# A change to a kernel

A Trainium2 kernel in raw Bass. Each change is traced through the code before it is run; then its result is given, and at the end why.

## The inputs

From the reference program:

~~~python
kernel_name = 'mk_prb_d1_jaxref_r4_607e33'
_drawn_inputs = setup_inputs
def setup_inputs(seed: int=0):
    np.random.seed(seed)
    _w = jnp.asarray
    def _L0_attn_setup():
        import jax, jax.numpy as jnp
        import numpy as np
        EMBED_DIM = 256
        NUM_HEADS = 16
        HEAD_DIM = EMBED_DIM // NUM_HEADS
        SCALING = HEAD_DIM ** (-0.5)
        key = jax.random.key(seed)
        k1, k2, k3, k4, k5 = jax.random.split(key, 5)
        B, S, E, H = (2, 512, EMBED_DIM, NUM_HEADS)
        x = jax.random.normal(k1, (B, S, E), dtype=jnp.float32)
        W_A = jax.random.normal(k2, (H, E), dtype=jnp.float32) * E ** (-0.5)
        W_V = jax.random.normal(k3, (E, E), dtype=jnp.float32) * E ** (-0.5)
        W_O = jax.random.normal(k4, (E, E), dtype=jnp.float32) * E ** (-0.5)
        b_O = jax.random.normal(k5, (E,), dtype=jnp.float32) * 0.01
        return {'x': x, 'W_A': W_A, 'W_V': W_V, 'W_O': W_O, 'b_O': b_O}
    _L0_attn_in = _L0_attn_setup()
    def _L0_ffn_setup():
        import jax, jax.numpy as jnp
        import numpy as np
        B, S, D, E, K = (4, 512, 256, 8, 2)
        H = 4 * D
        key = jax.random.key(seed)
        k0, k1, k2, k3 = jax.random.split(key, 4)
        x = jax.random.normal(k0, (B, S, D), dtype=jnp.float32)
        router_w = jax.random.normal(k1, (E, D), dtype=jnp.float32) * 0.02
        w1 = jax.random.normal(k2, (E, H, D), dtype=jnp.float32) * 0.02
        w2 = jax.random.normal(k3, (E, D, H), dtype=jnp.float32) * 0.02
        return {'x': x, 'router_w': router_w, 'w1': w1, 'w2': w2}
    _L0_ffn_in = _L0_ffn_setup()
    _d = {'L0_attn_x': _L0_attn_in['x'], 'L0_attn_W_A': _L0_attn_in['W_A'], 'L0_attn_W_V': _L0_attn_in['W_V'], 'L0_attn_W_O': _L0_attn_in['W_O'], 'L0_attn_b_O': _L0_attn_in['b_O'], 'L0_ffn_router_w': _L0_ffn_in['router_w'], 'L0_ffn_w1': _L0_ffn_in['w1'], 'L0_ffn_w2': _L0_ffn_in['w2']}
    _x0 = _d['L0_attn_x']
    _d['L0_attn_x'] = jax.random.normal(jax.random.fold_in(jax.random.key(seed), 1), (4, 1024, 256), dtype=_x0.dtype)
    del _x0
    return _d
def setup_inputs(seed=0):
    import zlib
    import numpy as np
    out = dict(_drawn_inputs(seed))
    spreads = {}
    factors = {'L0_attn_W_A': 2.862, 'L0_attn_b_O': 5.825}
    for name, (base, spread) in spreads.items():
        noise = np.random.default_rng([zlib.crc32(name.encode()), seed]).standard_normal(out[name].shape)
        drawn = base * np.exp(spread * noise) if base else spread * noise
        out[name] = jnp.asarray(drawn.astype(out[name].dtype))
    for name, factor in factors.items():
        out[name] = (out[name] * factor).astype(out[name].dtype)
    return out
~~~

## The kernel

This version passes the check below. Parts that the changes do not touch are left out, as marked.

~~~python
import itertools
from contextlib import ExitStack
import concourse.bass as bass
from concourse import mybir
F32 = mybir.dt.float32
F16 = mybir.dt.float16
BF16 = mybir.dt.bfloat16
I32 = mybir.dt.int32
U32 = mybir.dt.uint32
U16 = mybir.dt.uint16
ALU = mybir.AluOpType
ACT = mybir.ActivationFunctionType
AX = mybir.AxisListType
P = 128
B, S, D = 4, 1024, 256
NH, HD = 16, 16
NE, H = 8, 1024
TOK = B * S
NT = TOK // P
NJ = S // P
KD = D // P
KH = H // P
NP = 32
TS = 256
NTILE = (2 * TOK) // TS + NE - 1
NCOL = NTILE * TS // P
ROW = 2 * D + 2 * NE
PADROWS = 2 * P
NZ = S + P
HG = NH // NJ
NU = B * NJ
SH = 6
LATE = NU - NJ
MAYBE = 2 * TOK // TS
PC = 2
PIECE = 1024
NPIECE = NE * 4
PRE = 4
KB = 16
NBLK = 2 * NT // KB
NPAIR = NT // 2
NWARM = 60
BIG = 1e30
SCALE = float(HD) ** -0.5
EPS = 1e-5
C_ID, C_S, C_PAD, C_KEY, C_E = 0, P, P + NTILE, P + NTILE + NCOL, P + NTILE + NCOL + NE
C_F = C_E + NE
C_UT, C_ONE, C_NI = 0, P, 2 * P
C_B = 3 * P
C_TOK, C_IA, C_IR = 0, 4 * NT, 4 * NT + NCOL
C_H = C_IR + P
def build(nc, x, wlz, wvT, woT, b_o, w1T, w2T, const_f, const_b, const_h, zeros, out):
# ... lines 53 to 58 left out
    with ExitStack() as ctx:
        xn_dram = nc.dram_tensor("xn_table", [TOK + PADROWS, ROW], U16).ap()
        z_dram = nc.dram_tensor("z_reversed", [B, NJ, HG, 2, NZ], BF16).ap()
        xn_g = xn_dram[0:TOK, :].rearrange("(b t p) d -> t p b d", p=P, t=NJ)
        xn_w8 = xn_dram[0:TOK, :].rearrange("(b t p) d -> p t b d", p=P, t=NJ)
        cursor = [16512]
        def sb(name, shape, dt, zone=None):
            size = 4 if dt in (F32, I32, U32) else 2
            for n in shape[1:]:
                size *= n
            c = cursor if zone is None else zone
            t = nc.alloc_sbuf_tensor_at(name, shape, dt, offset=c[0])
            c[0] += (size + 31) // 32 * 32
            return t
        w1_at = cursor[0]
        w1s = sb("w1s", [P, NE, 2, KD, H], BF16)
        w2_at = cursor[0]
        w2s = sb("w2s", [P, NE, KH, 2 * D], BF16)
        EXP = 2 * KD * H * 2
# ... lines 78 to 82 left out
        zone = [w2_at + 3 * EXP]
# ... lines 84 to 92 left out
        zone = [cursor[0]]
        vs = sb("v_split", [P, 3, 2, NH, NJ, HD], BF16)
        av = sb("attn_conv", [P, 3, 2, NH * HD, NJ // 2], F32, zone)
        assert zone[0] == cursor[0]
        zone = [cursor[0]]
        at = sb("attn_rows", [P, 4, D], F32, zone)
        y = sb("y", [P, 2, D], F32, zone)
        bo = sb("b_o", [P, D], F32, zone)
        xs = sb("x_sorted", [P, 2, 2, ROW], U16, zone)
        wo = sb("w_o", [P, KD, D], F32, zone)
        xT = sb("xT_split", [P, 2, KD, TS], BF16, zone)
        act = sb("gelu", [P, 2, 2 * TS], F32, zone)
        gh = sb("gelu_hi", [P, KH, TS], BF16, zone)
        gl_at = zone[0]
        gl = sb("gelu_lo", [P, KH, TS], BF16, zone)
        main_end = zone[0]
        zone = [cursor[0]]
        zhl = sb("z_split", [P, 2, NZ], BF16, zone)
        ez = sb("z_exp", [P, S], F32, zone)
        lgz = sb("logits_z", [P, NT, NP], F32, zone)
        prob = sb("prob", [P, NT, NE], F32, zone)
        t8 = sb("route_t8", [P, NT, NE], F32, zone)
        prod = sb("rank_of", [P, NT, 2, NE], F32, [zone[0]])
        q8 = sb("route_q8", [P, NT, NE], F32, zone)
        cnt = sb("route_cnt", [P, NT, NE], F32, zone)
        oh = sb("onehot", [P, NT, 2, NE], F32, zone)
        rank = sb("rank", [P, NE, NT], F32, zone)
        posf = sb("pos_f", [P, NT, 2], F32, zone)
        posi = sb("pos_i", [P, NT, 2], I32, zone)
        c32 = sb("cols32", [P, 4, NT], F32, zone)
        first_e = sb("not_first_expert", [P, NT, NE], BF16, zone)
        first_t = sb("not_first_tile", [P, NE, NT], BF16, zone)
        both = sb("mask", [P, NE, NT], BF16, zone)
        prefix = sb("mask_prefix", [P, NE, NT], BF16, zone)
        assert zone[0] <= gl_at, (zone[0], gl_at)
        zone = [gl_at]
        wcat = sb("w_cat", [P, KD, NP], F32, zone)
        wv = sb("w_v", [P, KD, D], F32, zone)
        cursor[0] = max(main_end, zone[0])
        aoT = sb("attn_outT", [P, 2, KD, P], F32)
        cf = sb("const_f", [P, C_F], F32)
        cb = sb("const_b", [P, C_B], BF16)
        st = sb("stats", [P, NJ, 6], F32)
        mv = sb("mean_var", [P, NT, 2], F32)
        std = sb("std", [P, NT], F32)
        rstd = sb("rstd", [P, NT], F32)
        nmr = sb("minus_mean_rstd", [P, NT], F32)
        zst = sb("z_stats", [P, 4], F32)
        eps = sb("eps", [P, 1], F32)
        warm = sb("warm", [P, 1], F32)
        colA = sb("place_col", [P, 2 * NT, 2], F16)
        colR = sb("place_row", [P, 2 * NT, 2], F16)
        e8 = sb("per_expert", [P, 7, NE], F32)
        e8i = sb("per_expert_i", [P, 3, NE], I32)
        e64 = sb("expert_pairs", [P, 3, NE, NE], F32)
        teoh = sb("tile_onehot", [P, NTILE, NE], F32)
        tef = sb("tile_place_f", [P, NTILE + 1], F32)
        tei = sb("tile_place", [P, NTILE + 1], I32)
        idt = sb("list", [P, NCOL], U32)
        g8 = sb("gate8", [P, 2, NE], F32)
        gate = sb("gate", [P, 2], F32)
        assert cursor[0] <= nc.sbuf_usable_end, (cursor[0], nc.sbuf_usable_end)
        bank = [ctx.enter_context(nc.psum_tensor(f"bank{i}", [P, 512], F32)) for i in range(4)]
        psz = ctx.enter_context(nc.psum_tensor("bank45", [P, 2, 512], F32))
        bank6 = ctx.enter_context(nc.psum_tensor("bank6", [P, 512], F32))
        bank7 = ctx.enter_context(nc.psum_tensor("bank7", [P, 512], F32))
# ... lines 159 to 167 left out
        ident = cf[:, C_ID:C_ID + P]
        def sems(text):
            return [ctx.enter_context(nc.semaphore(n)) for n in text.split()]
        cf_in, cb_in, ch_in, wcat_in, wv_in, wo_in, pads_out, x_out, xn_out, z_out, w8_out = sems(
            "cf_in cb_in ch_in wcat_in wv_in wo_in pads_out x_out xn_out z_out w8_out")
        x_in = sems(" ".join(f"x_in{g}" for g in range(NJ)))
        stage_in = sems(" ".join(f"stage_in{g}" for g in range(PRE + 1)))
        T_in = sems("T_in0 T_in1")
        g_in = sems("g_in0 g_in1")
        acc_out, = sems("acc_out")
        consts_done, zpad_done, stats_done, aggr_done, std_done, rstd_done, coef_done, xn_done = sems(
            "consts_done zpad_done stats_done aggr_done std_done rstd_done coef_done xn_done")
        tp_done, evac_act, evac_dve, lg_done, lgA_done, lgB_done, whi_done, wlo_done = sems(
            "tp_done evac_act evac_dve lg_done lgA_done lgB_done whi_done wlo_done")
        vmm_done, vhi_done, vneg_done, vlo_done = sems("vmm_done vhi_done vneg_done vlo_done")
        ztp_done, zmax_done, zneg_done, zexp_done, zrec_done, zhi_done, zsplit_done = sems(
            "ztp_done zmax_done zneg_done zexp_done zrec_done zhi_done zsplit_done")
        route, rsub_done, route_exp, mask_done, gates_done, cnt_done, order_done = sems(
            "route rsub_done route_exp mask_done gates_done cnt_done order_done")
        cols_done, ohv_done, rows_done, listmm_done, list_done, tiles_done = sems(
            "cols_done ohv_done rows_done listmm_done list_done tiles_done")
        xT_in, hl_hi, hl_done, g1_done, gelu_done, glo_done, g2_done, y_done = sems(
            "xT_in hl_hi hl_done g1_done gelu_done glo_done g2_done y_done")
        g8_done, gate_done, conv_done, aoevac_done, aotp_done, aoT_done, wo_done, at_done = sems(
            "g8_done gate_done conv_done aoevac_done aotp_done aoT_done wo_done at_done")
        def evac_wait(eng, i):
            if i % 4 == 3:
                eng.wait_ge(evac_dve, i // 4 + 1)
            else:
                eng.wait_ge(evac_act, i - i // 4 + 1)
        def w_piece(place, q):
            if q < 2:
                return w1s[:, place, 0, q], w1s[:, place, 1, q], lambda s: s[:, :]
            half = w2s[:, place, (q - 2) * KH // 2:(q - 1) * KH // 2]
            return half[:, :, 0:D], half[:, :, D:2 * D], lambda s: s[:, :].rearrange("p (c d) -> p c d", d=D)
        def v_place(b):
            return vlast if b == B - 1 else vs[:, b]
        def acc_before(n):
            return 2 * n + sum(u % 2 for m in range(n) for u in proj_at(m))
        def conv_at(n):
            if n < 4:
                return [PC + 2 * n, PC + 2 * n + 1]
            return [n + SH] if n + SH < NU else []
        def proj_at(n):
            if n < 4:
                return [0, 1] if n == 3 else []
            late = LATE + 2
            if n < late:
                return [n - 2]
            u = LATE + 2 * (n - late)
            return [u, u + 1] if u < NU else []
        def out_place(u):
            return u % 2 if u >= LATE else 0
        def for_tiles(eng, run):
            def units(n):
                run(n, [divmod(u, NJ) for u in conv_at(n)], [divmod(u, NJ) for u in proj_at(n)])
            for n in range(MAYBE):
                units(n)
            eng.wait_ge(tiles_done, 1)
            used = eng.value_load(tei[0:1, NTILE:NTILE + 1], min_val=2 * TOK // TS, max_val=NTILE)
            for n in range(MAYBE, NTILE):
                with eng.If(used > n):
                    units(n)
        block = ctx.enter_context(nc.Block())
        @block.sync
        def _(sp):
            def x_load(g):
                sp.dma_start(xw[:, B * g:B * (g + 1), :], x_g[g]).then_inc(x_in[g], 16)
            x_load(0)
            sp.dma_start(cf[:, :], const_f).then_inc(cf_in, 16)
            x_load(1)
# ... lines 239 to 241 left out
            sp.dma_start(wv[:, :, :], wvT.rearrange("(k p) n -> p k n", p=P)).then_inc(wv_in, 16)
            sp.dma_start(cb[:, :], const_b).then_inc(cb_in, 16)
            sp.dma_start(ch[:, :], const_h).then_inc(ch_in, 16)
            for g in range(NJ):
                sp.wait_ge(hl_done, B * (g + 1))
                k = B * (g % (NJ // 2))
                sp.dma_start(xn_g[g, :, :, 0:2 * D], xh[2 * g // NJ][:, k:k + B].rearrange("p t l d -> p t (l d)").bitcast(U16)).then_inc(xn_out, 16)
            sp.dma_start(xn_dram[TOK:TOK + PADROWS, :], zeros.bitcast(U16)).then_inc(pads_out, 16)
            sp.dma_start(out[TOK:TOK + PADROWS, :], zeros[:, 0:D]).then_inc(pads_out, 16)
            def load_piece(c):
                e = sp.value_load(e8i[0:1, 2, c // 4:c // 4 + 1], min_val=0, max_val=NE - 1)
                if c > PRE:
                    sp.wait_ge(wlo_done, c)
                _hi, _lo, view = w_piece(c // 4, c % 4)
                src = w1_v[e, c % 4] if c % 4 < 2 else w2_v[e, c % 4 - 2]
                sp.dma_start(view(stage[min(c, PRE)]), src).then_inc(stage_in[min(c, PRE)], 16)
            def toeplitz(u):
                src = z_dram[u // NJ, u % NJ]
                src = bass.AP(src.tensor, src.offset, [[1, P], [NZ, HG * 2], [1, S]])
                sp.dma_start(tz[:, u % 2].rearrange("p h l s -> p (h l) s"), src).then_inc(T_in[u % 2], 16)
            def x_turn(n):
                sp.wait_ge(g_in[n % 2], 32 * (n // 2) + 32)
                if n > 0:
                    sp.wait_ge(g1_done, 4 * n)
                for m in range(2):
                    sp.dma_start(xT[:, :, :, m * P:(m + 1) * P].rearrange("p l k n -> p (l k) n"),
                                 xs[:, n % 2, m, 0:2 * D].bitcast(BF16), transpose=True).then_inc(xT_in, 16)
                if n >= MAYBE:
                    sp.wait_ge(xT_in, 32 * (n + 1))
            sp.wait_ge(order_done, 1)
            for c in range(PRE):
                load_piece(c)
            sp.wait_ge(zsplit_done, 1)
            for b in range(B):
                sp.dma_start(z_dram[b].rearrange("u h l s -> (u h) l s"), zhl[NP * b:NP * b + NH, :, :]
                             ).then_inc(z_out, 16)
            sp.wait_ge(z_out, 16 * B)
            for u in range(2):
                toeplitz(u)
            load_piece(PRE)
            sp.wait_ge(gates_done, 1)
            for j in range(NJ):
                sp.dma_start(xn_w8[:, j, :, 2 * D:ROW], t8[:, B * j:B * (j + 1), :].bitcast(U16)).then_inc(w8_out, 16)
            sp.wait_ge(list_done, 1)
            x_turn(0)
            sp.dma_start(wo[:, :, :], woT.rearrange("(k p) n -> p k n", p=P)).then_inc(wo_in, 16)
            sp.dma_start(bo[:, :], b_o.partition_broadcast(P)).then_inc(wo_in, 16)
            def reload(u):
                if u + 2 < NU:
                    sp.wait_ge(conv_done, u + 1)
                    toeplitz(u + 2)
            for u in range(PC):
                reload(u)
            for n in range(MAYBE):
                if 0 < n and n + PRE < NPIECE:
                    load_piece(n + PRE)
                x_turn(n + 1)
                for u in conv_at(n):
                    reload(u)
            sp.wait_ge(tiles_done, 1)
            used = sp.value_load(tei[0:1, NTILE:NTILE + 1], min_val=2 * TOK // TS, max_val=NTILE)
            for n in range(MAYBE, NTILE - 1):
                with sp.If(used > n):
                    x_turn(n + 1)
        @block.gpsimd
        def _(pool):
            nc.gpsimd.memset(zhl[:, :, S:NZ], 0.0).then_inc(zpad_done, 1)
            def halves(t):
                half = xh[2 * t // NT][:, t % (NT // 2)]
                pool.wait_ge(xn_done, t + 1)
                nc.gpsimd.tensor_copy(half[:, 0, :], xw[:, t, :]).then_inc(hl_hi, 1)
                pool.wait_ge(hl_hi, t + 1)
                nc.gpsimd.tensor_tensor(half[:, 1, :], xw[:, t, :], half[:, 0, :],
                                        ALU.subtract).then_inc(hl_done, 1)
            for t in range(NT):
                halves(t)
                if t >= NT // 2 and t % B == B - 1:
                    pool.wait_ge(x_in[NJ - 1], 16)
                    q = t // B - NJ // 2
                    nc.gpsimd.dma_start(out_b[q], x_cp[q]).then_inc(x_out, 16)
            def gather(n):
                for m in range(2):
                    nc.gpsimd.indirect_dma_start(
                        out=xs[:, n % 2, m, :], out_offset=None, in_=xn_dram[:, :],
                        in_offset=bass.IndirectOffsetOnAxis(ap=idt[:, 2 * n + m:2 * n + m + 1], axis=0),
                    ).then_inc(g_in[n % 2], 16)
            def tile(n, convs, projs):
                ahead = acc_before(n)
                if n + 2 < NTILE:
                    pool.wait_ge(gate_done, n + 1)
                    pool.wait_ge(xT_in, 32 * (n + 1))
                    gather(n + 2)
                if projs and projs[-1][1] % 2 == 1:
                    add_rows(*projs[-1], ahead)
                    ahead = ahead + 1
                for m in range(2):
                    pool.wait_ge(y_done, 2 * n + m + 1)
                    if n == 0:
                        pool.wait_ge(x_out, 16 * B)
                    if m == 0 and n > 0:
                        pool.wait_ge(acc_out, 16 * ahead)
                    nc.gpsimd.indirect_dma_start(
                        out=out[:, :], out_offset=bass.IndirectOffsetOnAxis(
                            ap=idt[:, 2 * n + m:2 * n + m + 1], axis=0),
                        in_=y[:, m, :], in_offset=None, compute_op=ALU.add,
                    ).then_inc(acc_out, 16)
                if n >= MAYBE - 1:
                    pool.wait_ge(acc_out, 16 * acc_before(n + 1))
            def add_rows(b, j, ahead):
                pool.wait_ge(at_done, NJ * b + j + 1)
                pool.wait_ge(acc_out, 16 * ahead)
                k = (j - 1) % 4
                nc.gpsimd.dma_start(out_pair[(NJ // 2) * b + j // 2], at[:, k:k + 2, :],
                                    accum_op=ALU.add).then_inc(acc_out, 16)
            pool.wait_ge(xn_out, 16 * NJ)
            pool.wait_ge(w8_out, 16 * NJ)
            pool.wait_ge(pads_out, 32)
            pool.wait_ge(z_out, 16 * B)
            pool.wait_ge(list_done, 1)
            gather(0)
            gather(1)
            for_tiles(pool, tile)
        @block.scalar
        def _(a):
            def std_of(g):
                a.wait_ge(aggr_done, B * (g + 1))
                nc.scalar.activation(std[:, B * g:B * (g + 1)], mv[:, B * g:B * (g + 1), 1], ACT.Sqrt,
                                     bias=eps[:, :]).then_inc(std_done, 1)
            def norm(t):
                if t % B == 0:
                    a.wait_ge(coef_done, t // B + 1)
                nc.scalar.activation(xw[:, t, :], xw[:, t, :], ACT.Identity, bias=nmr[:, t:t + 1],
                                     scale=rstd[:, t:t + 1]).then_inc(xn_done, 1)
            def turned_in(i):
                if i % 4 == 3:
                    return
                a.wait_ge(tp_done, i + 1)
                nc.scalar.activation(xnT[:, i, :], ps_t[i % 4][:, :], ACT.Copy).then_inc(evac_act, 1)
            def v_hi(i):
                a.wait_ge(vmm_done, i + 1)
                b, j = i // 4, 2 * (i % 4)
                nc.scalar.activation(v_place(b)[:, 0, :, j:j + 2, :].rearrange("p h j d -> p j h d"),
                                     ps_v[i].rearrange("p (j h d) -> p j h d", j=2, h=NH),
                                     ACT.Copy).then_inc(vhi_done, 1)
            def v_lo(i):
                a.wait_ge(vneg_done, i + 1)
                b, j = i // 4, 2 * (i % 4)
                nc.scalar.activation(v_place(b)[:, 1, :, j:j + 2, :].rearrange("p h j d -> p j h d"),
                                     ps_v[i].rearrange("p (j h d) -> p j h d", j=2, h=NH),
                                     ACT.Copy).then_inc(vlo_done, 1)
            def split_hi(n, place, q):
                hi, _lo, view = w_piece(place, q)
                if n < 0:
                    a.wait_ge(stage_in[n + PRE], 16)
                    s = stage[n + PRE]
                else:
                    a.wait_ge(stage_in[PRE], 16 * (n + 1))
                    s = stage[PRE]
                nc.scalar.activation(hi, view(s), ACT.Copy).then_inc(whi_done, 1)
            def evacuate(u, b, j):
                a.wait_ge(conv_done, u + 1)
                dst = av[:, b % (B - 1), :, HG * HD * j:HG * HD * (j + 1), :].rearrange("p f c i -> p f i c")
                nc.scalar.activation(dst, ps_c.rearrange("p (f i) c -> p f i c", f=2),
                                     ACT.Copy).then_inc(aoevac_done, 1)
# ... lines 406 to 422 left out
            for i in range(NPAIR):
# ... lines 424 to 426 left out
                if i == 1:
                    a.wait_ge(rsub_done, 1)
                    nc.scalar.activation(prob[:, :, :], prob[:, :, :], ACT.Exp).then_inc(route_exp, 1)
                if i == 5:
                    a.wait_ge(zneg_done, 1)
# ... lines 432 to 446 left out
            def turned(b, j):
                a.wait_ge(aotp_done, NJ * b + j + 1)
                o = out_place(NJ * b + j)
                nc.scalar.activation(aoT[:, o, :, ::-1], ps_ot[o].rearrange("p (k n) -> p k n", k=KD),
                                     ACT.Copy).then_inc(aoT_done, 1)
            def tile(n, convs, projs):
                for q in range(4):
                    a.wait_ge(g1_done, 4 * n + q + 1)
                    if n > 0 or q >= 2:
                        a.wait_ge(glo_done, 4 * n + q - 1)
                    nc.scalar.activation(act[:, q % 2, :], ps_h[q][:, :], ACT.Gelu)
                    nc.scalar.activation(gh[:, 2 * q:2 * q + 2, :].rearrange("p c n -> p (c n)"), ps_h[q][:, :],
                                         ACT.Gelu).then_inc(gelu_done, 1)
                if len(convs) == 2:
                    evacuate(NJ * convs[0][0] + convs[0][1], *convs[0])
                if projs:
                    turned(*projs[0])
                if convs:
                    evacuate(NJ * convs[-1][0] + convs[-1][1], *convs[-1])
                if len(projs) == 2:
                    turned(*projs[1])
                if n + PRE < NPIECE:
                    split_hi(n, *divmod(n + PRE, 4))
# ... lines 470 to 473 left out
        def _(pe):
            def turn(i):
                pe.wait_ge(xn_done, 2 * i + 2)
                if i >= 4:
                    evac_wait(pe, i - 4)
                for t in range(2):
                    for k in range(KD):
                        ins = nc.tensor.transpose(ps_t[i % 4][:, (2 * t + k) * P:(2 * t + k + 1) * P],
                                                  xw[:, 2 * i + t, k * P:(k + 1) * P], ident)
                ins.then_inc(tp_done, 1)
            def logits(i):
                evac_wait(pe, i)
                for t in (2 * i, 2 * i + 1):
                    to = ps_lg[t // (NT // 2)][:, t % (NT // 2) * NP:(t % (NT // 2) + 1) * NP]
                    for k in range(KD):
                        ins = nc.tensor.matmul(to, xnT[:, i, (2 * (t % 2) + k) * P:(2 * (t % 2) + k + 1) * P],
                                               wcat[:, k, :], start=(k == 0), stop=(k == KD - 1),
                                               skip_group_check=True)
                    ins.then_inc(lg_done, 1)
            def values(i):
                b, j = i // 4, 2 * (i % 4)
                if i >= 4:
                    pe.wait_ge(vlo_done, i - 3 if i < NPAIR - 2 else i - 2)
                for h in range(2):
                    t = B * (j + h) + b
                    for k in range(KD):
                        ins = nc.tensor.matmul(ps_v[i][:, h * D:(h + 1) * D],
                                               xnT[:, t // 2, (2 * (t % 2) + k) * P:(2 * (t % 2) + k + 1) * P],
                                               wv[:, k, :], start=(h + k == 0), stop=False,
                                               skip_group_check=True)
                ins.then_inc(vmm_done, 1)
            def minus_hi(i):
                b, j = i // 4, 2 * (i % 4)
                pe.wait_ge(vhi_done, i + 1)
                nc.tensor.matmul(ps_v[i].rearrange("p (j h d) -> p j h d", j=2, h=NH), cb[:, C_NI:C_NI + P],
                                 v_place(b)[:, 0, :, j:j + 2, :].rearrange("p h j d -> p j h d"),
                                 start=False, stop=True, skip_group_check=True).then_inc(vneg_done, 1)
            def z_turn():
                pe.wait_ge(lgA_done, 1)
                pe.wait_ge(lgB_done, 1)
                for j in range(NJ):
                    ins = nc.tensor.transpose(psz[:, j // 4, (j % 4) * P:(j % 4 + 1) * P],
                                              lgz[:, B * j:B * (j + 1), :].rearrange("p b n -> p (b n)"), ident)
                ins.then_inc(ztp_done, 1)
            def counts():
                pe.wait_ge(mask_done, 1)
                nc.tensor.matmul(ps_cnt[:, 0:NE], cb[:, C_ONE:C_ONE + P], prefix[:, :, NT - 1],
                                 start=True, stop=True, skip_group_check=True)
                nc.tensor.matmul(ps_cnt[:, NE:2 * NE], cb[:, C_UT:C_UT + P], prefix[:, :, NT - 1],
                                 start=True, stop=True, skip_group_check=True).then_inc(cnt_done, 1)
            def list_block(u):
                pe.wait_ge(rows_done, u + 1)
                pe.wait_ge(ohv_done, u + 1)
                for k in range(KB):
                    ins = nc.tensor.matmul(ps_list, ohr[:, u % 2, k], ohv[:, u % 2, k],
                                           start=(u == 0 and k == 0), stop=(u == NBLK - 1 and k == KB - 1),
                                           skip_group_check=True)
                ins.then_inc(listmm_done, 1)
            def busy():
                pe.wait_ge(consts_done, 5)
                for _ in range(NWARM):
                    nc.tensor.matmul(psz[:, 0, 0:D], first_t[:, :, :].rearrange("p e t -> p (e t)")[:, 0:P],
                                     first_e[:, :, :].rearrange("p t e -> p (t e)"), start=True, stop=True,
                                     skip_group_check=True)
# ... lines 538 to 562 left out
            def convolve(u, b, j):
# ... lines 564 to 566 left out
                for h in range(HG):
                    for k in range(NJ):
                        for tl, vl in ((0, 0), (0, 1), (1, 0)):
                            v = v_place(b)[:, vl, HG * j + h, 0:NJ - k, :]
                            ins = nc.tensor.matmul(ps_c[:, k:NJ, h * HD:(h + 1) * HD],
# ... lines 572 to 574 left out
                                                   stop=(k == NJ - 1 and tl == 1), skip_group_check=True)
                ins.then_inc(conv_done, 1)
            def turn_out(b, j):
                if j == 0:
                    pe.wait_ge(aoevac_done, NJ * b + NJ)
                u = NJ * b + j
                if u > 0:
                    pe.wait_ge(at_done, u if u <= LATE else u - 1)
                for c in range(KD):
                    ins = nc.tensor.transpose(ps_ot[out_place(u)][:, c * P:(c + 1) * P],
                                              av[:, b % (B - 1), j // 4, c * P:(c + 1) * P, j % 4], ident)
                ins.then_inc(aotp_done, 1)
            def project_out(b, j):
                pe.wait_ge(aoT_done, NJ * b + j + 1)
                o = out_place(NJ * b + j)
                for c in range(KD):
                    ins = nc.tensor.matmul(ps_o[o], aoT[:, o, c, :], wo[:, c, :], start=(c == 0), stop=(c == KD - 1))
                ins.then_inc(wo_done, 1)
            def tile(n, convs, projs):
                e = pe.value_load(tei[0:1, n:n + 1], min_val=0, max_val=NE - 1)
                pe.wait_ge(xT_in, 32 * (n + 1))
                split = 4 * (n // 4)
                if n < NPIECE:
                    pe.wait_ge(wlo_done, split + 2)
                for q in range(4):
                    if q == 3:
                        pe.wait_ge(gelu_done, 4 * n + 1)
                    elif n > 0:
                        pe.wait_ge(gelu_done, 4 * n if q == 0 else 4 * n + q - 3)
                    for c in (2 * q, 2 * q + 1):
                        o = ps_h[q][:, (c % 2) * TS:(c % 2 + 1) * TS]
                        for k in range(KD):
                            for wl, xl in ((0, 0), (0, 1), (1, 0)):
                                ins = nc.tensor.matmul(o, w1s[:, e, wl, k, c * P:(c + 1) * P], xT[:, xl, k, :],
                                                       start=(k == 0 and wl + xl == 0),
                                                       stop=(k == KD - 1 and wl == 1))
                    ins.then_inc(g1_done, 1)
                if len(convs) == 2:
                    convolve(NJ * convs[0][0] + convs[0][1], *convs[0])
                if n == 3:
                    pe.wait_ge(wo_in, 32)
                if projs:
                    turn_out(*projs[0])
                if convs:
                    convolve(NJ * convs[-1][0] + convs[-1][1], *convs[-1])
                if projs and convs:
                    project_out(*projs[0])
                if len(projs) == 2:
                    turn_out(*projs[1])
                if n < NPIECE:
                    pe.wait_ge(wlo_done, split + 4)
                for m in range(2):
                    if n > 0:
                        pe.wait_ge(y_done, 2 * n + m - 1)
                    for c in range(KH):
                        if m == 0 and c % 2 == 0:
                            pe.wait_ge(glo_done, 4 * n + c // 2 + 1)
                        hi, lo = gh[:, c, m * P:(m + 1) * P], gl[:, c, m * P:(m + 1) * P]
                        nc.tensor.matmul(ps_y[m], hi, w2s[:, e, c, D:2 * D], start=(c == 0), stop=False)
                        nc.tensor.matmul(ps_y[m], hi, w2s[:, e, c, 0:D], start=False, stop=False)
                        ins = nc.tensor.matmul(ps_y[m], lo, w2s[:, e, c, 0:D], start=False, stop=(c == KH - 1))
                    ins.then_inc(g2_done, 1)
                    if m == 0:
                        for p in projs[1:] if convs else projs:
                            project_out(*p)
# ... lines 640 to 645 left out
        def _(v):
# ... lines 647 to 650 left out
            nc.vector.memset(first_t[:, :, 0:1], 0.0).then_inc(consts_done, 1)
            def stats(t):
                if t % B == 0:
                    v.wait_ge(x_in[t // B], 16)
                nc.vector.bn_stats(st[:, t % NJ, :], xw[:, t, :]).then_inc(stats_done, 1)
            def aggr(t):
                v.wait_ge(stats_done, t + 1)
                nc.vector.bn_aggr(mv[:, t, :], st[:, t % NJ, :]).then_inc(aggr_done, 1)
            def coefs(g):
                lo, hi = B * g, B * (g + 1)
                v.wait_ge(std_done, g + 1)
                nc.vector.reciprocal(rstd[:, lo:hi], std[:, lo:hi]).then_inc(rstd_done, 1)
                v.wait_ge(rstd_done, g + 1)
                nc.vector.scalar_tensor_tensor(nmr[:, lo:hi], mv[:, lo:hi, 0], -1.0, rstd[:, lo:hi],
                                               ALU.mult, ALU.mult).then_inc(coef_done, 1)
            def turned_in(i):
                v.wait_ge(tp_done, i + 1)
                nc.vector.tensor_copy(xnT[:, i, :], ps_t[i % 4][:, :]).then_inc(evac_dve, 1)
# ... lines 669 to 682 left out
            done = [0]
            def step(ins):
                done[0] += 1
                ins.then_inc(route, 1)
                v.wait_ge(route, done[0])
            def wide(col):
                return col.unsqueeze(2).to_broadcast([P, NT, NE])
            v.wait_ge(lgA_done, 1)
# ... lines 691 to 694 left out
            def flat(z):
                return z[:, :, :].rearrange("p a b -> p (a b)")
            left = lg
            for i in range(2):
                step(nc.vector.tensor_reduce(c[i], left, AX.X, ALU.max))
                step(nc.vector.tensor_tensor(q8[:, :, :], left, wide(c[i]), ALU.is_equal))
                if i == 0:
                    nc.vector.tensor_tensor(prob[:, :, :], lg, wide(c[0]), ALU.subtract).then_inc(rsub_done, 1)
                step(nc.vector.tensor_tensor_scan(flat(cnt), flat(first_e), flat(q8), 0.0, ALU.mult, ALU.add))
                step(nc.vector.scalar_tensor_tensor(oh[:, :, i, :], cnt[:, :, :], 1.0, q8[:, :, :],
                                                    ALU.is_equal, ALU.mult))
                if i == 0:
                    step(nc.vector.scalar_tensor_tensor(t8[:, :, :], oh[:, :, 0, :], -BIG, lg, ALU.mult, ALU.add))
                    left = t8[:, :, :]
            both_te = both[:, :, :].rearrange("p e t -> p t e")
            step(nc.vector.tensor_tensor(both[:, :, :], oh[:, :, 0, :].rearrange("p t e -> p e t"),
                                         oh[:, :, 1, :].rearrange("p t e -> p e t"), ALU.add))
            nc.vector.tensor_tensor_scan(flat(prefix), flat(first_t), flat(both), 0.0, ALU.mult,
                                         ALU.add).then_inc(mask_done, 1)
            v.wait_ge(ztp_done, 1)
            nc.vector.tensor_reduce(zst[:, 0:1], psz[:, :, :].rearrange("p a n -> p (a n)"), AX.X,
                                    ALU.max).then_inc(zmax_done, 1)
            v.wait_ge(zmax_done, 1)
            nc.vector.tensor_scalar(zst[:, 1:2], zst[:, 0:1], -SCALE, None, ALU.mult).then_inc(zneg_done, 1)
            v.wait_ge(cnt_done, 1)
            e = [e8[:, i, :] for i in range(7)]
            key, before, held_by = (e64[:, i, :, :] for i in range(3))
            step(nc.vector.tensor_scalar(e8i[:, 0, :], ps_cnt[:, 0:NE], float(TS - 1), None, ALU.add))
            step(nc.vector.tensor_scalar(e8i[:, 1, :], e8i[:, 0, :], 8, None, ALU.arith_shift_right))
            step(nc.vector.tensor_copy(e[0], e8i[:, 1, :]))
            step(nc.vector.scalar_tensor_tensor(e[1], ps_cnt[:, 0:NE], float(NE), cf[:, C_KEY:C_KEY + NE],
                                                ALU.mult, ALU.add))
            step(nc.vector.tensor_tensor(before, e[1].unsqueeze(1).to_broadcast([P, NE, NE]),
                                         e[1].unsqueeze(2).to_broadcast([P, NE, NE]), ALU.is_gt))
            step(nc.vector.tensor_tensor(held_by, before, e[0].unsqueeze(1).to_broadcast([P, NE, NE]), ALU.mult))
            step(nc.vector.tensor_reduce(e[2], held_by, AX.X, ALU.add))
            step(nc.vector.scalar_tensor_tensor(e[3], e[2], float(TS), ps_cnt[:, NE:2 * NE], ALU.mult, ALU.add))
# ... lines 732 to 751 left out
            v.wait_ge(zexp_done, 1)
            nc.vector.reciprocal(zst[:, 3:4], zst[:, 2:3]).then_inc(zrec_done, 1)
            v.wait_ge(ch_in, 16)
            v.wait_ge(hl_done, NT)
            tok = ch[:, C_TOK:C_TOK + 4 * NT].rearrange("p (k h) -> p k h", h=2)
            def pairs(rows):
                return rows.rearrange("p k (c h) -> p k c h", h=2)
            def iota(at, n):
                return pairs(ch[:, at:at + n].unsqueeze(1).to_broadcast([P, KB, n]))
            def per_row(col, n):
                return col.unsqueeze(2).to_broadcast([P, KB, n // 2, 2])
            def one_hots(u):
                if u >= 2:
                    v.wait_ge(listmm_done, u - 1)
                k = slice(KB * u, KB * (u + 1))
                nc.vector.tensor_tensor(pairs(oha[:, u % 2]), iota(C_IA, NCOL), per_row(colA[:, k], NCOL),
                                        ALU.is_equal).then_inc(cols_done, 1)
                nc.vector.tensor_tensor(pairs(ohr[:, u % 2]), iota(C_IR, P), per_row(colR[:, k], P),
                                        ALU.is_equal).then_inc(rows_done, 1)
                v.wait_ge(cols_done, u + 1)
                nc.vector.tensor_tensor(pairs(ohv[:, u % 2]), pairs(oha[:, u % 2]), per_row(tok[:, k], NCOL),
                                        ALU.mult).then_inc(ohv_done, 1)
            for u in range(NBLK):
                one_hots(u)
                if u == 1:
                    v.wait_ge(zhi_done, 1)
                    nc.vector.scalar_tensor_tensor(zhl[:, 1, 0:S], ez[:, :], zst[:, 3:4], zhl[:, 0, 0:S],
                                                   ALU.mult, ALU.subtract).then_inc(zsplit_done, 1)
            v.wait_ge(route_exp, 1)
            step(nc.vector.tensor_reduce(c[2], prob[:, :, :], AX.X, ALU.add))
            step(nc.vector.reciprocal(c[3], c[2]))
            step(nc.vector.tensor_tensor(t8[:, :, :], both_te, prob[:, :, :], ALU.mult))
            nc.vector.tensor_tensor(t8[:, :, :], t8[:, :, :], wide(c[3]), ALU.mult).then_inc(gates_done, 1)
            v.wait_ge(listmm_done, NBLK)
            pad = cf[:, C_PAD:C_PAD + NCOL]
            step(nc.vector.scalar_tensor_tensor(idf[:, 0, :], ps_list, 0.0, pad, ALU.is_equal, ALU.mult))
            step(nc.vector.scalar_tensor_tensor(idf[:, 1, :], ps_list, 0.0, idf[:, 0, :], ALU.is_le, ALU.add))
            nc.vector.scalar_tensor_tensor(idt[:, :], ps_list, float(TOK // 2 - 1), idf[:, 1, :],
                                           ALU.add, ALU.add).then_inc(list_done, 1)
            tiles = cf[:, C_S:C_S + NTILE].unsqueeze(2).to_broadcast([P, NTILE, NE])
            step(nc.vector.tensor_tensor(e[6], e[2], e[0], ALU.add))
            step(nc.vector.tensor_tensor(ge[:, 0], tiles, e[6].unsqueeze(1).to_broadcast([P, NTILE, NE]), ALU.is_ge))
            step(nc.vector.tensor_tensor(ge[:, 1], tiles, e[2].unsqueeze(1).to_broadcast([P, NTILE, NE]), ALU.is_ge))
            step(nc.vector.tensor_tensor(teoh[:, :, :], ge[:, 1], ge[:, 0], ALU.subtract))
            step(nc.vector.tensor_reduce(tef[:, 0:NTILE], ge[:, 0], AX.X, ALU.add))
# ... lines 797 to 799 left out
            def split_lo(n, place, q):
                hi, lo, view = w_piece(place, q)
                v.wait_ge(whi_done, n + PRE + 1)
                s = stage[n + PRE] if n < 0 else stage[PRE]
                nc.vector.tensor_tensor(lo, view(s), hi, ALU.subtract).then_inc(wlo_done, 1)
            def gates(n):
                v.wait_ge(g_in[n % 2], 32 * (n // 2) + 32)
                nc.vector.tensor_tensor(g8[:, :, :], xs[:, n % 2, :, 2 * D:ROW].bitcast(F32),
                                        teoh[:, n:n + 1, :].to_broadcast([P, 2, NE]),
                                        ALU.mult).then_inc(g8_done, 1)
                v.wait_ge(g8_done, n + 1)
                nc.vector.tensor_reduce(gate[:, :], g8[:, :, :], AX.X, ALU.add).then_inc(gate_done, 1)
            def rows(b, j):
                v.wait_ge(wo_done, NJ * b + j + 1)
                nc.vector.tensor_tensor(at[:, j % 4, :], ps_o[out_place(NJ * b + j)], bo[:, :],
                                        ALU.add).then_inc(at_done, 1)
            def tile(n, convs, projs):
                for q in range(4):
                    v.wait_ge(gelu_done, 4 * n + q + 1)
                    nc.vector.tensor_tensor(gl[:, 2 * q:2 * q + 2, :].rearrange("p c n -> p (c n)"),
                                            act[:, q % 2, :],
                                            gh[:, 2 * q:2 * q + 2, :].rearrange("p c n -> p (c n)"),
                                            ALU.subtract).then_inc(glo_done, 1)
                more = n + 1 < NTILE
                if n == 3:
                    v.wait_ge(wo_in, 32)
                if projs and convs:
                    rows(*projs[0])
                if n + PRE < NPIECE:
                    split_lo(n, *divmod(n + PRE, 4))
                for m in range(2):
                    v.wait_ge(g2_done, 2 * n + m + 1)
                    if n > 0:
                        v.wait_ge(acc_out, 16 * acc_before(n))
                    nc.vector.tensor_scalar(y[:, m, :], ps_y[m], gate[:, m:m + 1], None,
                                            ALU.mult).then_inc(y_done, 1)
                    if m == 0:
                        for p in projs[1:] if convs else projs:
                            rows(*p)
                if more:
                    gates(n + 1)
# ... lines 841 to 846 left out
def kernel(**inputs):
# ... lines 848 to 858 left out
    cb = np.zeros((P, C_B), np.float32)
# ... lines 860 to 862 left out
    cb = cb.astype(ml_dtypes.bfloat16)
# ... lines 864 to 869 left out
    def laid(a, *order):
        a = np.asarray(a)
        return np.ascontiguousarray(a.transpose(order) if order else a)
# ... lines 873 to 889 left out
    args = [nc.dram_tensor(n, a.shape, mb.dt.from_np(a.dtype), kind="ExternalInput").ap() for n, a in arrays.items()]
    args.append(nc.dram_tensor("out", (TOK + PADROWS, D), F32, kind="ExternalOutput").ap())
# ... lines 892 to 895 left out
~~~

## The check

Each version is built for the chip and then run in the instruction-level simulator with its race detector on. The run must end, and the outputs must be finite and agree with the reference within bounds. A version can fail by a data race, a semaphore race, a deadlock, NaN or inf, wrong values, a read of memory that it has not written, or a refusal by the build. The simulator fills memory that was never written with NaN and refuses most reads of bytes that still belong to an earlier tile.

## Change 1, to the kernel above

~~~diff
--- before.py
+++ after.py
@@ -100,7 +100,7 @@
         bo = sb("b_o", [P, D], F32, zone)
         xs = sb("x_sorted", [P, 2, 2, ROW], U16, zone)
         wo = sb("w_o", [P, KD, D], F32, zone)
-        xT = sb("xT_split", [P, 2, KD, TS], BF16, zone)
+        xT = sb("xT_split", [P, 2, 2, KD, TS], BF16, zone)
         act = sb("gelu", [P, 2, 2 * TS], F32, zone)
         gh = sb("gelu_hi", [P, KH, TS], BF16, zone)
         gl_at = zone[0]
@@ -124,15 +124,18 @@
         first_t = sb("not_first_tile", [P, NE, NT], BF16, zone)
         both = sb("mask", [P, NE, NT], BF16, zone)
         prefix = sb("mask_prefix", [P, NE, NT], BF16, zone)
+        colA = sb("place_col", [P, 2 * NT, 2], F16, zone)
+        colR = sb("place_row", [P, 2 * NT, 2], F16, zone)
         assert zone[0] <= gl_at, (zone[0], gl_at)
         zone = [gl_at]
         wcat = sb("w_cat", [P, KD, NP], F32, zone)
         wv = sb("w_v", [P, KD, D], F32, zone)
+        cb = sb("const_b", [P, C_B], BF16, zone)
+        st = sb("stats", [P, NJ, 6], F32, zone)
+        e64 = sb("expert_pairs", [P, 3, NE, NE], F32, zone)
         cursor[0] = max(main_end, zone[0])
         aoT = sb("attn_outT", [P, 2, KD, P], F32)
         cf = sb("const_f", [P, C_F], F32)
-        cb = sb("const_b", [P, C_B], BF16)
-        st = sb("stats", [P, NJ, 6], F32)
         mv = sb("mean_var", [P, NT, 2], F32)
         std = sb("std", [P, NT], F32)
         rstd = sb("rstd", [P, NT], F32)
@@ -140,12 +143,9 @@
         zst = sb("z_stats", [P, 4], F32)
         eps = sb("eps", [P, 1], F32)
         warm = sb("warm", [P, 1], F32)
-        colA = sb("place_col", [P, 2 * NT, 2], F16)
-        colR = sb("place_row", [P, 2 * NT, 2], F16)
         e8 = sb("per_expert", [P, 7, NE], F32)
         e8i = sb("per_expert_i", [P, 3, NE], I32)
-        e64 = sb("expert_pairs", [P, 3, NE, NE], F32)
-        teoh = sb("tile_onehot", [P, NTILE, NE], F32)
+        teoh = sb("tile_onehot", [P, NTILE, NE], BF16)
         tef = sb("tile_place_f", [P, NTILE + 1], F32)
         tei = sb("tile_place", [P, NTILE + 1], I32)
         idt = sb("list", [P, NCOL], U32)
@@ -174,6 +174,7 @@
         stage_in = sems(" ".join(f"stage_in{g}" for g in range(PRE + 1)))
         T_in = sems("T_in0 T_in1")
         g_in = sems("g_in0 g_in1")
+        xT_in = sems("xT_in0 xT_in1")
         acc_out, = sems("acc_out")
         consts_done, zpad_done, stats_done, aggr_done, std_done, rstd_done, coef_done, xn_done = sems(
             "consts_done zpad_done stats_done aggr_done std_done rstd_done coef_done xn_done")
@@ -186,8 +187,8 @@
             "route rsub_done route_exp mask_done gates_done cnt_done order_done")
         cols_done, ohv_done, rows_done, listmm_done, list_done, tiles_done = sems(
             "cols_done ohv_done rows_done listmm_done list_done tiles_done")
-        xT_in, hl_hi, hl_done, g1_done, gelu_done, glo_done, g2_done, y_done = sems(
-            "xT_in hl_hi hl_done g1_done gelu_done glo_done g2_done y_done")
+        hl_hi, hl_done, g1_done, gelu_done, glo_done, g2_done, y_done = sems(
+            "hl_hi hl_done g1_done gelu_done glo_done g2_done y_done")
         g8_done, gate_done, conv_done, aoevac_done, aotp_done, aoT_done, wo_done, at_done = sems(
             "g8_done gate_done conv_done aoevac_done aotp_done aoT_done wo_done at_done")
         def evac_wait(eng, i):
@@ -225,8 +226,9 @@
                 units(n)
             eng.wait_ge(tiles_done, 1)
             used = eng.value_load(tei[0:1, NTILE:NTILE + 1], min_val=2 * TOK // TS, max_val=NTILE)
-            for n in range(MAYBE, NTILE):
-                with eng.If(used > n):
+            with ExitStack() as nest:
+                for n in range(MAYBE, NTILE):
+                    nest.enter_context(eng.If(used > n))
                     units(n)
         block = ctx.enter_context(nc.Block())
         @block.sync
@@ -261,13 +263,13 @@
                 sp.dma_start(tz[:, u % 2].rearrange("p h l s -> p (h l) s"), src).then_inc(T_in[u % 2], 16)
             def x_turn(n):
                 sp.wait_ge(g_in[n % 2], 32 * (n // 2) + 32)
-                if n > 0:
-                    sp.wait_ge(g1_done, 4 * n)
+                if n > 1:
+                    sp.wait_ge(g1_done, 4 * (n - 1))
                 for m in range(2):
-                    sp.dma_start(xT[:, :, :, m * P:(m + 1) * P].rearrange("p l k n -> p (l k) n"),
-                                 xs[:, n % 2, m, 0:2 * D].bitcast(BF16), transpose=True).then_inc(xT_in, 16)
+                    sp.dma_start(xT[:, n % 2, :, :, m * P:(m + 1) * P].rearrange("p l k n -> p (l k) n"),
+                                 xs[:, n % 2, m, 0:2 * D].bitcast(BF16), transpose=True).then_inc(xT_in[n % 2], 16)
                 if n >= MAYBE:
-                    sp.wait_ge(xT_in, 32 * (n + 1))
+                    sp.wait_ge(xT_in[n % 2], 32 * (n // 2) + 32)
             sp.wait_ge(order_done, 1)
             for c in range(PRE):
                 load_piece(c)
@@ -279,11 +281,9 @@
             for u in range(2):
                 toeplitz(u)
             load_piece(PRE)
-            sp.wait_ge(gates_done, 1)
-            for j in range(NJ):
-                sp.dma_start(xn_w8[:, j, :, 2 * D:ROW], t8[:, B * j:B * (j + 1), :].bitcast(U16)).then_inc(w8_out, 16)
             sp.wait_ge(list_done, 1)
-            x_turn(0)
+            for n in range(2):
+                x_turn(n)
             sp.dma_start(wo[:, :, :], woT.rearrange("(k p) n -> p k n", p=P)).then_inc(wo_in, 16)
             sp.dma_start(bo[:, :], b_o.partition_broadcast(P)).then_inc(wo_in, 16)
             def reload(u):
@@ -295,14 +295,15 @@
             for n in range(MAYBE):
                 if 0 < n and n + PRE < NPIECE:
                     load_piece(n + PRE)
-                x_turn(n + 1)
+                x_turn(n + 2)
                 for u in conv_at(n):
                     reload(u)
             sp.wait_ge(tiles_done, 1)
             used = sp.value_load(tei[0:1, NTILE:NTILE + 1], min_val=2 * TOK // TS, max_val=NTILE)
-            for n in range(MAYBE, NTILE - 1):
-                with sp.If(used > n):
-                    x_turn(n + 1)
+            with ExitStack() as nest:
+                for n in range(MAYBE, NTILE - 2):
+                    nest.enter_context(sp.If(used > n))
+                    x_turn(n + 2)
         @block.gpsimd
         def _(pool):
             nc.gpsimd.memset(zhl[:, :, S:NZ], 0.0).then_inc(zpad_done, 1)
@@ -329,7 +330,7 @@
                 ahead = acc_before(n)
                 if n + 2 < NTILE:
                     pool.wait_ge(gate_done, n + 1)
-                    pool.wait_ge(xT_in, 32 * (n + 1))
+                    pool.wait_ge(xT_in[n % 2], 32 * (n // 2) + 32)
                     gather(n + 2)
                 if projs and projs[-1][1] % 2 == 1:
                     add_rows(*projs[-1], ahead)
@@ -353,6 +354,9 @@
                 k = (j - 1) % 4
                 nc.gpsimd.dma_start(out_pair[(NJ // 2) * b + j // 2], at[:, k:k + 2, :],
                                     accum_op=ALU.add).then_inc(acc_out, 16)
+            pool.wait_ge(gates_done, 1)
+            for j in range(NJ):
+                nc.gpsimd.dma_start(xn_w8[:, j, :, 2 * D:ROW], t8[:, B * j:B * (j + 1), :].bitcast(U16)).then_inc(w8_out, 16)
             pool.wait_ge(xn_out, 16 * NJ)
             pool.wait_ge(w8_out, 16 * NJ)
             pool.wait_ge(pads_out, 32)
@@ -592,7 +596,7 @@
                 ins.then_inc(wo_done, 1)
             def tile(n, convs, projs):
                 e = pe.value_load(tei[0:1, n:n + 1], min_val=0, max_val=NE - 1)
-                pe.wait_ge(xT_in, 32 * (n + 1))
+                pe.wait_ge(xT_in[n % 2], 32 * (n // 2) + 32)
                 split = 4 * (n // 4)
                 if n < NPIECE:
                     pe.wait_ge(wlo_done, split + 2)
@@ -605,7 +609,7 @@
                         o = ps_h[q][:, (c % 2) * TS:(c % 2 + 1) * TS]
                         for k in range(KD):
                             for wl, xl in ((0, 0), (0, 1), (1, 0)):
-                                ins = nc.tensor.matmul(o, w1s[:, e, wl, k, c * P:(c + 1) * P], xT[:, xl, k, :],
+                                ins = nc.tensor.matmul(o, w1s[:, e, wl, k, c * P:(c + 1) * P], xT[:, n % 2, xl, k, :],
                                                        start=(k == 0 and wl + xl == 0),
                                                        stop=(k == KD - 1 and wl == 1))
                     ins.then_inc(g1_done, 1)
@@ -716,6 +720,11 @@
                                     ALU.max).then_inc(zmax_done, 1)
             v.wait_ge(zmax_done, 1)
             nc.vector.tensor_scalar(zst[:, 1:2], zst[:, 0:1], -SCALE, None, ALU.mult).then_inc(zneg_done, 1)
+            v.wait_ge(route_exp, 1)
+            step(nc.vector.tensor_reduce(c[2], prob[:, :, :], AX.X, ALU.add))
+            step(nc.vector.reciprocal(c[3], c[2]))
+            step(nc.vector.tensor_tensor(t8[:, :, :], both_te, prob[:, :, :], ALU.mult))
+            nc.vector.tensor_tensor(t8[:, :, :], t8[:, :, :], wide(c[3]), ALU.mult).then_inc(gates_done, 1)
             v.wait_ge(cnt_done, 1)
             e = [e8[:, i, :] for i in range(7)]
             key, before, held_by = (e64[:, i, :, :] for i in range(3))
@@ -777,11 +786,6 @@
                     v.wait_ge(zhi_done, 1)
                     nc.vector.scalar_tensor_tensor(zhl[:, 1, 0:S], ez[:, :], zst[:, 3:4], zhl[:, 0, 0:S],
                                                    ALU.mult, ALU.subtract).then_inc(zsplit_done, 1)
-            v.wait_ge(route_exp, 1)
-            step(nc.vector.tensor_reduce(c[2], prob[:, :, :], AX.X, ALU.add))
-            step(nc.vector.reciprocal(c[3], c[2]))
-            step(nc.vector.tensor_tensor(t8[:, :, :], both_te, prob[:, :, :], ALU.mult))
-            nc.vector.tensor_tensor(t8[:, :, :], t8[:, :, :], wide(c[3]), ALU.mult).then_inc(gates_done, 1)
             v.wait_ge(listmm_done, NBLK)
             pad = cf[:, C_PAD:C_PAD + NCOL]
             step(nc.vector.scalar_tensor_tensor(idf[:, 0, :], ps_list, 0.0, pad, ALU.is_equal, ALU.mult))
~~~

### Trace

1. The hunks in order.
 - `xT` gains a slot dimension.
 - `colA` and `colR` move to the end of the routing zone. `cb`, `st` and `e64` move behind `wv` in the `gl_at` zone. `teoh` becomes BF16.
 - `xT_in` becomes two semaphores.
 - The conditional tiles become nested `If`s through `ExitStack`.
 - `x_turn` writes slot `n % 2`, with `g1_done` waits one tile looser. The SP prologue turns tiles 0 and 1, and the loop turns n+2.
 - The `w8_out` DMAs move from SP to the Pool queue.
 - The Pool and PE waits and the matmul operand follow the slots.
 - The gate arithmetic moves ahead of `cnt_done` on Vector.

2. Main zone offsets, relative to its base: `at` 0, `y` 4096, `bo` 6144, `xs` 7168, `wo` 11392, `xT` 13440 (4096 bytes, slots at 13440 and 15488), `act` 17536, `gh` 21632, `gl_at` 25728, end 29824.
 Routing zone: `zhl` 0, `ez` 4608, `lgz` 8704, `prob` 12800, `t8` 13824, `q8` 14848, `cnt` 15872, `oh` 16896, `rank` 18944, `posf` 19968, `posi` 20224, `c32` 20480, `first_e` 20992, `first_t` 21504, `both` 22016, `prefix` 22528, `colA` 23040, `colR` 23296, end 23552. The assert against 25728 holds.

3. `gl_at` zone: 256 + 2048 + 768 + 192 + 768 = 4032 bytes, inside the 4096 of `gl`. The cursor follows `main_end`, up 2048. Leaving the permanent area are `cb` 768, `st` 192, `colA` and `colR` 512, `e64` 768, and `teoh` drops from 1248 to 640 padded. That is 2848 saved against 2048 spent, so the total falls by 800 bytes.

4. Does `gl` overwrite `cb`, `st` or `e64` while they are needed? `gl` is first written by Vector in tile 0 after `gelu_done` 1, which follows `g1_done` 1 on PE. The last printed readers of `cb` are `minus_hi` and `counts`, earlier PE matmuls, and the Trainium skill (TensorE page) says matmuls start and complete in program order. `st` and `e64` serve Vector's earlier phases. In the printed lines nothing reads them in a tile.

5. Who overwrites `colA` and `colR`? Only `gh`, by ScalarE after `g1_done` 1. Their printed readers are `one_hots`, whose results feed `listmm_done` and `list_done`, which the gathers and thus xT wait for. Ordered.

6. Does `x_turn(0)` destroy `t8` before the gate DMAs read it? It writes 13440 to 15488, over `prob`, `t8` and part of `q8`. SP no longer waits for `gates_done`, but it waits for `g_in[0]` at 32. Pool issues `gather(0)` only after `pool.wait_ge(w8_out, 16 * NJ)`, meaning all eight DMAs. `list_done` also comes after the gate arithmetic on Vector. The later `wo` load covers part of `lgz` and part of `prob`, and stands behind the same waits.

7. `x_turn(1)` is new before tile 0. It writes 15488 to 17536: the end of `q8`, all of `cnt`, the front of `oh`, and `prod`, which aliases `q8`/`cnt`. After `list_done` the next printed Vector lines read `cf`, `e`, `ge`, and write `e`, `ge`, `teoh` and `tef`. None of the named routing buffers appears. The home of `ge` is in left-out lines; it is not among the printed zone entries. That remains an unseen point.

8. Slot reuse. `x_turn(2)` waits `g1_done` 4, the end of tile 0's reads of slot 0. `x_turn(17)` waits 64, the end of tile 15. `x_turn(38)` waits 148, the end of tile 36. Each matches tile n-2, and the PE operand uses `xT[:, n % 2, xl, k, :]`.

9. Semaphore mixing on `xT_in[0]`: tile 0 waits 32, tile 2 waits 64. Could tile 2's increments satisfy tile 0's wait? `x_turn(2)` needs `g1_done` 4, which PE reaches only after its own wait passed, and `g_in[0]` at 64, which needs Pool past its `xT_in[0]` wait. The two transposes of one tile share a semaphore, but only their full sum is awaited. For `g_in[0]`, `gather(2)` waits for `gate_done` 1 and for tile 0's transposes, so both earlier waiters have passed.

10. Can SP deadlock with its deeper lookahead? Iteration 0: `x_turn(2)` needs `gather(2)` at the start of Pool tile 0, which needs gate 0 and xT 0, both available. `g1_done` 4 needs weight pieces 0 and 1. Iteration 1: `load_piece(5)` waits `wlo_done` 5, given in Vector tile 0 from piece 4, loaded in the prologue. `x_turn(3)` needs Pool tile 1, therefore `y_done` 2, which needs nothing SP still holds.
 Middle, n = 10: Pool tile 10 needs the `y_done` of tile 9. Vector tile 9 needs piece 13, loaded at iteration 9. PE tile 9 convolves unit 15, whose Toeplitz load was issued by `reload(13)` at iteration 7. PE tile 10 needs `wlo_done` 10, long met. No cycle.

11. The tail. With `used` = U, SP turns through U+1, capped at 38. `gather(U+1)` ran in Pool tile U-1, and `g1_done` 4U came from tile U-1. The unconditional `x_turn(32)` and `x_turn(33)` need gathers of tiles 30 and 31, always run. The extra turns are awaited by `if n >= MAYBE`. Vector's last `gates(U)` reads an issued gather.

12. Nested `If`s: `used > n` is monotone in n, so skipping everything inside once false equals the separate conditions. `ExitStack` closes last in, first out, after the last body, and no unconditional code stands between bodies. Register use at seven levels cannot be counted from the printed lines; the same `used` serves all.

13. Gate arithmetic moved earlier: can `v.wait_ge(route_exp, 1)` hang? ScalarE gives it at i == 1 after `rsub_done`, already issued. Its `zneg_done` wait comes at i == 5, and `zneg_done` also precedes the new wait. In the former order Vector waited `zexp_done` before the one-hots, so ScalarE's path to i == 1 could not need `rows_done`. A need for `order_done` there would be in left-out lines; PE's `counts` needs only `mask_done`. No cycle appears.

14. Are the moved values intact? `prob` is complete at `route_exp`, and `both`, `c[2]`, `c[3]` use `step` waits. `t8` must survive until Pool's DMA reads it. `prod` starts at 14848, exactly where `t8` ends. Whether the omitted 732 to 751 reuse `t8`, `prob` or `c` as scratch cannot be read; no printed reader does.

15. Pool's DMAs: source and destination both U16, so no cast. The `t8` slice [128, 4, 16] matches 4 rows by 16 columns. The columns are disjoint from SP's `xn_g` writes, and both sets are awaited before a gather. Pool reaches the `gates_done` wait after all `halves`, so Vector's `hl_done` wait is not blocked.

16. `teoh` in BF16 holds 0 or 1, exact. The output of a subtract is no accumulation, and mixed F32 and BF16 inputs are legal on Vector, which computes in FP32. The transposes all stay on SP, one stream, so the corruption of two streams does not arise.

17. Nothing found fails. The riskiest new access is the early `x_turn(1)` write over former `cnt` and `oh`, closed by `sp.wait_ge(list_done, 1)` plus the `g_in[1]` wait. The `t8` overwrite is closed by Pool's `w8_out` wait. What remains open includes scratch use and the place of `ge` in omitted lines. The forecast is that the version passes.

Verdict before the run: it passes the check (chance of passing: 84 in 100).

### Result

The version passed the check. It also gave the right result on a Trainium2 chip.

## Why change 1 passed

A near version failed with a semaphore race:

~~~text
SemaphoreRace: Pool (I-1090) waits for semaphore $169 xT_in >= 32, which can be met by SP (I-239) (incremented it to 16), SP (I-240) (incremented it to 32) and also by SP (I-242) (incremented it to 48), SP (I-243) (incremented it to 64): on hardware the wait may pass after either.
~~~

From that version to this one:

~~~diff
--- before.py
+++ after.py
@@ -175,4 +175,5 @@
         T_in = sems("T_in0 T_in1")
         g_in = sems("g_in0 g_in1")
+        xT_in = sems("xT_in0 xT_in1")
         acc_out, = sems("acc_out")
         consts_done, zpad_done, stats_done, aggr_done, std_done, rstd_done, coef_done, xn_done = sems(
@@ -187,6 +188,6 @@
         cols_done, ohv_done, rows_done, listmm_done, list_done, tiles_done = sems(
             "cols_done ohv_done rows_done listmm_done list_done tiles_done")
-        xT_in, hl_hi, hl_done, g1_done, gelu_done, glo_done, g2_done, y_done = sems(
-            "xT_in hl_hi hl_done g1_done gelu_done glo_done g2_done y_done")
+        hl_hi, hl_done, g1_done, gelu_done, glo_done, g2_done, y_done = sems(
+            "hl_hi hl_done g1_done gelu_done glo_done g2_done y_done")
         g8_done, gate_done, conv_done, aoevac_done, aotp_done, aoT_done, wo_done, at_done = sems(
             "g8_done gate_done conv_done aoevac_done aotp_done aoT_done wo_done at_done")
@@ -267,7 +268,7 @@
                 for m in range(2):
                     sp.dma_start(xT[:, n % 2, :, :, m * P:(m + 1) * P].rearrange("p l k n -> p (l k) n"),
-                                 xs[:, n % 2, m, 0:2 * D].bitcast(BF16), transpose=True).then_inc(xT_in, 16)
-                if n >= MAYBE + 1:
-                    sp.wait_ge(xT_in, 32 * (n + 1))
+                                 xs[:, n % 2, m, 0:2 * D].bitcast(BF16), transpose=True).then_inc(xT_in[n % 2], 16)
+                if n >= MAYBE:
+                    sp.wait_ge(xT_in[n % 2], 32 * (n // 2) + 32)
             sp.wait_ge(order_done, 1)
             for c in range(PRE):
@@ -330,5 +331,5 @@
                 if n + 2 < NTILE:
                     pool.wait_ge(gate_done, n + 1)
-                    pool.wait_ge(xT_in, 32 * (n + 1))
+                    pool.wait_ge(xT_in[n % 2], 32 * (n // 2) + 32)
                     gather(n + 2)
                 if projs and projs[-1][1] % 2 == 1:
@@ -596,5 +597,5 @@
             def tile(n, convs, projs):
                 e = pe.value_load(tei[0:1, n:n + 1], min_val=0, max_val=NE - 1)
-                pe.wait_ge(xT_in, 32 * (n + 1))
+                pe.wait_ge(xT_in[n % 2], 32 * (n // 2) + 32)
                 split = 4 * (n // 4)
                 if n < NPIECE:
~~~

The change lets SP issue `x_turn(1)` straight after `x_turn(0)`, so four transposes can be in flight. The easiest break is therefore counting their completions. The near version put them all on one `xT_in`. Its message says Pool's wait for 32 can be met by SP I-239 and I-240, and also by I-242 and I-243, likely the pairs of tiles 0 and 1. The Trainium skill (DMA page) states the chip rule: up to 16 engines finish independently, so two DMAs in flight on one semaphore can fill each other's count.

Here `.then_inc(xT_in[n % 2], 16)` sends tile 1 to another semaphore. PE and Pool wait with `xT_in[n % 2], 32 * (n // 2) + 32`, which needs everything issued so far on that slot. Tile 2 returns to `xT_in[0]`, but `x_turn(2)` first waits for `g1_done` 4, after PE's wait, and for `g_in[0]` 64. That count needs `gather(2)`, issued after Pool's own `xT_in[0]` wait. Both waiters have passed before tile 2 adds anything.

No chip run of the near version is shown.

The trace in hindsight. The forecast was right. Step 9 decided it: it tied tile 2's increments to `g1_done` 4 and `g_in[0]` 64. It examined only tiles 0 and 2; that tile 1 counts elsewhere, the point of the near version's failure, was left to step 1's "`xT_in` becomes two semaphores". Step 17 ranked the early `x_turn(1)` write as riskiest instead. Recounted: `gl_at` 25728, routing end 23552, 4032 bytes behind `gl_at`, 800 bytes saved, waits 4, 64 and 148. Steps 7, 13 and 14 rested partly on left-out lines (the place of `ge`, ScalarE's path to i == 1, scratch use); step 12 left register use open. The pass settles those for the simulator, and the correct chip run agrees.

To carry over. When a change lets DMAs of the next tile start before the waits on the current tile's DMAs have passed, check that the two tiles count on different semaphores, unless only their full sum is awaited or the next tile's DMAs start only after the current tile's have completed. Then check that each semaphore's next user is issued only after every waiter of its previous one has passed, or after the increments which those waiters count, unless only the full sum of both is awaited.
